# A change to a kernel

A Trainium2 kernel in raw Bass. Each change is traced through the code before it is run; then its result is given, and at the end why.

## The inputs

From the reference program:

~~~python
kernel_name = 'mk_seq_preln_d2_jaxref_r8_10c911'
~~~

The reference program's inputs, by name, type and shape:

~~~text
L0_attn_x: float32 [16, 512, 128]
L0_attn_Wq: float32 [128, 128]
L0_attn_Wk: float32 [128, 128]
L0_attn_Wv: float32 [128, 128]
L0_ffn_w_gate: int32 [384, 128]
L0_ffn_w_up: int32 [384, 128]
L0_ffn_w_down: int32 [128, 384]
L1_attn_mask: int32 [2, 256]
L1_attn_Wq: float32 [128, 128]
L1_attn_Wk: float32 [128, 128]
L1_attn_Wv: float32 [128, 128]
L1_attn_gq: float32 [8]
L1_attn_bq: float32 [8]
L1_attn_gk: float32 [8]
L1_attn_bk: float32 [8]
L1_attn_Wo: float32 [128, 128]
L1_attn_bo: float32 [128]
L1_ffn_norm_w: float32 [128]
L1_ffn_router_w: float32 [128, 8]
L1_ffn_w1: float32 [8, 128, 256]
L1_ffn_w3: float32 [8, 128, 256]
L1_ffn_w2: float32 [8, 256, 128]
~~~

## The kernel

This version passes the check below. Parts that the changes do not touch are left out, as marked.

~~~python
from contextlib import ExitStack
import concourse.bass as bass
from concourse import mybir
F32 = mybir.dt.float32
BF16 = mybir.dt.bfloat16
I32 = mybir.dt.int32
U32 = mybir.dt.uint32
ALU = mybir.AluOpType
ACT = mybir.ActivationFunctionType
X_AXIS = mybir.AxisListType.X
P = 128
BATCHES, SEQ, DIM = 16, 512, 128
TILES = SEQ // P
HEADS, HD = 16, 8
QUADS = HEADS // 4
STEPS = BATCHES * QUADS
SLOT = 64
MCOL = 48
HIDDEN = 384
EXPERTS, FF, LOOPS = 8, 256, 2
NEG = -1e30
RSQRT_SEED = float(0x5F3759DF)
def at_least(eng, sem, count, most=None):
    if isinstance(count, int):
        if most is not None:
            count = min(count, most)
        if count <= 0:
            return
    eng.wait_ge(sem, count)
def within(v, end):
    return not isinstance(v, int) or 0 <= v < end
class Chain:
    def __init__(self, eng, sem, start):
        self.eng, self.sem, self.start, self.n = eng, sem, start, 0
    def link(self, ins):
        self.n += 1
        ins.then_inc(self.sem, 1)
        self.eng.wait_ge(self.sem, self.start + self.n)
RSQRT_LINKS = 9
def rsqrt_seed(c, y, v):
    c.link(c.eng.tensor_scalar(y.bitcast(I32), v.bitcast(I32), -0.5, RSQRT_SEED, ALU.mult, ALU.add))
def newton(c, y, v, t):
    e = c.eng
    c.link(e.tensor_tensor(t, y, y, ALU.mult))
    c.link(e.scalar_tensor_tensor(t, v, -0.5, t, ALU.mult, ALU.mult))
    return e.scalar_tensor_tensor(y, t, 1.5, y, ALU.add, ALU.mult)
def rsqrt(c, y, v, t):
    rsqrt_seed(c, y, v)
    for k in range(2):
        c.link(newton(c, y, v, t))
    return newton(c, y, v, t)
MOMENT_LINKS = 4
LN_LINKS = MOMENT_LINKS + 1 + RSQRT_LINKS + 1
def tile_of(t, i):
    return t[:, bass.ds(i, 1), :].rearrange("p a d -> p (a d)")
class Norm:
    def __init__(self, sb):
        self.stats = sb("stats", [P, TILES, 6], F32)
        self.mean = sb("mean", [P, TILES], F32)
        self.diff = sb("diff", [P, TILES], F32)
        self.m2 = sb("m2", [P, TILES], F32)
# ... lines 62 to 72 stand in the diff
        c.link(e.tensor_tensor(self.diff[:, :], even, odd, ALU.subtract))
        e.tensor_scalar(self.mean[:, :], self.mean[:, :], 0.5, None, ALU.mult)
# ... lines 75 to 89 stand in the diff
        rawi = ctx.enter_context(nc.sbuf_tensor("rawi", [P, len(ints), P], I32))
        rawf = ctx.enter_context(nc.sbuf_tensor("rawf", [P, len(ints), P], F32))
        ps = ctx.enter_context(nc.psum_tensor("ps_setup", [P, 2, 512], F32))
        def sem(name):
            return ctx.enter_context(nc.semaphore(name))
        x_in, w_in, small_in, const, scaled, turned, taken = (
            sem(s) for s in ("x_in", "w_in", "small_in", "const", "scaled", "turned", "taken"))
        n_mats = len(mats) + len(ints)
        dests = [d for d, _ in mats] + [d for d, _ in ints]
        block = ctx.enter_context(nc.Block())
        @block.sync
        def _(sp):
            for k, (_, src) in enumerate(mats):
                sp.dma_start(raw[:, k, :], src).then_inc(w_in, 16)
            for k, (_, src) in enumerate(ints):
                sp.dma_start(rawi[:, k, :], src).then_inc(w_in, 16)
# ... lines 106 to 109 left out
        def _(act):
            for dst, src in w["small"]:
                act.dma_start(dst, src).then_inc(small_in, 16)
            act.wait_ge(small_in, 16 * len(w["small"]))
        @block.gpsimd
        def _(pool):
            for m in (w["ident"], w["identb"], w["mask_qk"], w["mask_kq"]):
                last = pool.memset(m[:, :], 0.0)
            last.then_inc(const, 1)
            pool.wait_ge(const, 1)
            for m in (w["ident"], w["identb"]):
                last = pool.affine_select(out=m[:, :], in_=m[:, :], compare_op=ALU.not_equal, fill=1.0, base=0,
                                          pattern=[[-1, P]], channel_multiplier=1)
            last.then_inc(const, 1)
# ... lines 124 to 133 left out
        def _(pe):
            pe.wait_ge(const, 2)
            pe.wait_ge(w_in, 16 * n_mats)
            for k in range(n_mats):
# ... lines 138 to 141 left out
                src = raw[:, k, :] if k < len(mats) else rawf[:, k - len(mats), :]
                pe.transpose(ps[:, k % 2, 0:P], src, w["ident"][:, :]).then_inc(turned, 1)
        @block.vector
        def _(dve):
            dve.wait_ge(w_in, 16 * n_mats)
            dve.tensor_scalar(rawf[:, :, :], rawi[:, :, :], 1.0 / 127.0, None, ALU.mult).then_inc(scaled, 1)
            for k, dst in enumerate(dests):
                dve.wait_ge(turned, k + 1)
                dve.tensor_copy(dst, ps[:, k % 2, 0:P]).then_inc(taken, 1)
            dve.wait_ge(taken, n_mats)
def attention(nc, tag, x, w, causal):
    scale = 1.0 if causal else float(DIM) ** -0.5
    with ExitStack() as ctx:
# ... lines 155 to 158 left out
        ps = ctx.enter_context(nc.psum_tensor(tag + "ps", [P, 8, 512], F32))
        S1, S2, T, O, OX, A = (0, 1), (2, 3), 4, 5, 6, 7
        psT = ps[:, T, :].bitcast(BF16).rearrange("p (a t) -> p a t", a=2)
        psOX = ps[:, OX, :].rearrange("p (t j c) -> p t j c", t=TILES, j=4)
        psA = ps[:, A, :]
        norm = Norm(sb)
        xn = sb("xn", [P, TILES, DIM], F32)
        xnT = sb("xnT", [P, SEQ], F32)
        qk = sb("qk", [P, 2, SEQ], F32)
        rest = sb("rest", [P, 2, SEQ], F32)
        parts = sb("parts", [P, 2, 2, TILES, HEADS, SLOT], BF16)
        vv = sb("vv", [P, 2, TILES, HEADS, 32], F32)
        KT = sb("KT", [P, 4, 2, SEQ], BF16)
        Q1 = sb("Q1", [P, 2, 4, SEQ], BF16)
        Q2 = sb("Q2", [P, 2, 4, SEQ], BF16)
# ... lines 174 to 179 left out
        ao = sb("ao", [P, 2, TILES, DIM], F32)
        if causal:
            gsum = sb("gsum", [P, 2 * TILES * HEADS], F32)
            gvar = sb("gvar", [P, 2 * TILES * HEADS], F32)
            grs = sb("grs", [P, 2 * TILES * HEADS], F32)
            gtmp = sb("gtmp", [P, 2 * TILES * HEADS], F32)
# ... lines 186 to 189 left out
        xn_ready = sem("xn_ready")
        a_made = sem("a_made")
        a_used = sem("a_used")
        h_cast, m_cast, parts_ready = sem("h_cast"), sem("m_cast"), sem("parts_ready")
        rest_m, rest_l = sem("rest_m"), sem("rest_l")
        t1_made, t1_used = sem("t1_made"), sem("t1_used")
        t2_made, t2_used = sem("t2_made"), sem("t2_used")
        s1_made, s1_used = sem("s1_made"), sem("s1_used")
        s2_made, exp_done = sem("s2_made"), sem("exp_done")
# ... lines 199 to 201 left out
        ln_chain, fin_chain, m_chain = sem("ln_chain"), sem("fin_chain"), sem("m_chain")
        if causal:
            head_chain, pool_chain = sem("head_chain"), sem("pool_chain")
            mean_ready, centred, squared, rstd_ready, qk_ready = (
                sem(s) for s in ("mean_ready", "centred", "squared", "rstd_ready", "qk_ready"))
            g_made, g_used = sem("g_made"), sem("g_used")
        FILLS = 4
        HEAD_LINKS = 3 + RSQRT_LINKS
        POOL_LINKS = 2
        ALL_FILLS = FILLS * BATCHES
        def run(eng, step):
            for n in range(-6, 8):
                step(n // 8, n % 8)
            with eng.Fori(1, STEPS // 8 - 1) as g:
                for r in range(8):
                    step(g, r)
            for n in range(STEPS - 8, STEPS + 5):
                step(n // 8, n % 8)
        def width(i):
            return P * (i + 1) if causal else SEQ
        def first(i):
            return P * i if causal else 0
        block = ctx.enter_context(nc.Block())
        @block.tensor
        def _(pe):
            pe.wait_ge(zeroed, 2)
            def step(g, r):
                n, b, qd = 8 * g + r, 2 * g + r // 4, r % 4
                def s1(u):
                    j, i = u // 4, u % 4
                    if u % 8 == 0:
                        at_least(pe, t1_used, 2 * n + 1 + u // 8)
                    at_least(pe, s1_used, 16 * n + u - 1)
                    mm = pe.matmul(ps[:, S1[u % 2], 0:width(i)], Q1[:, r % 2, j, i * P:(i + 1) * P],
                                   KT[:, r % 4, j // 2, 0:width(i)], start=True, stop=not causal)
                    if causal:
# ... lines 238 to 240 left out
                def s2(u):
                    j, i = u // 4, u % 4
                    if u == 0:
                        at_least(pe, t2_used, n - 1)
                    at_least(pe, exp_done, 16 * (n - 2) + u - 1)
                    mm = pe.matmul(ps[:, S2[u % 2], first(i):SEQ], KT[:, (r - 2) % 4, j // 2, i * P:(i + 1) * P],
                                   Q2[:, r % 2, j, first(i):SEQ], start=True, stop=not causal)
                    if causal:
                        mm = pe.matmul(ps[:, S2[u % 2], i * P:(i + 1) * P], w["identb"][:, :],
                                       w["mask_kq"][:, :], start=False, stop=True)
                    mm.then_inc(s2_made, 1)
                def av(k):
                    kt, j = k // 4, k % 4
                    if k == 0:
                        at_least(pe, exp_done, 16 * (n - 2))
                        at_least(pe, ot_ready, n - 3)
                        if (r - 3) % 4 == 0:
                            at_least(pe, a_used, FILLS * (2 * g + (r - 3) // 4 + 1))
# ... lines 259 to 264 left out
                def t1(pair, k):
                    if k == 0:
                        at_least(pe, t1_used, 2 * (n + 1) + pair)
                        at_least(pe, t2_used, n - 1 + pair, STEPS)
                        if pair == 0 and (r + 1) % 4 == 0:
                            at_least(pe, parts_ready, 2 * (2 * g + (r + 1) // 4 + 1))
                    par, q0 = ((r + 1) // 4) % 2, 4 * ((r + 1) % 4) + 2 * pair
                    which = 1 - k // 2
                    for t in (2 * (k % 2), 2 * (k % 2) + 1):
                        hs = parts[:, par, which, t, q0:q0 + 2, :].rearrange("p h c -> p (h c)")
                        mm = pe.transpose(psT[:, which, t * P:(t + 1) * P], hs, w["identb"][:, :])
                    if k == 3:
                        mm.then_inc(t1_made, 1)
                def t2(k):
                    if k == 0:
                        at_least(pe, m_ready, n)
                        at_least(pe, t1_used, 2 * (n + 1) + 1, 2 * STEPS)
                        at_least(pe, t2_used, n - 1)
                    par, q0 = ((r - 1) // 4) % 2, 4 * ((r - 1) % 4) + 2 * (k // 2)
                    for t in (2 * (k % 2), 2 * (k % 2) + 1):
                        hs = parts[:, par, 0, t, q0:q0 + 2, :].rearrange("p h c -> p (h c)")
                        mm = pe.transpose(psT[:, k // 2, t * P:(t + 1) * P], hs, w["identb"][:, :])
                    if k == 3:
                        mm.then_inc(t2_made, 1)
                def ox():
                    at_least(pe, ot_ready, n - 3)
                    at_least(pe, fin_chain, 2 * (n - 4))
                    for t in range(TILES):
                        mm = pe.transpose(ps[:, OX, t * P:(t + 1) * P], OT[:, r % 2, t * P:(t + 1) * P],
                                          w["ident"][:, :])
                    mm.then_inc(ox_made, 1)
                def bank_a(batch, k, src, weights):
                    at_least(pe, a_used, FILLS * batch + k)
                    if causal and k == 3:
                        at_least(pe, g_used, 2 * (b - 1), 2 * BATCHES)
                    for t in range(TILES):
                        if weights is None:
                            mm = pe.transpose(psA[:, t * P:(t + 1) * P], src[:, t, :], w["ident"][:, :])
                        else:
                            mm = pe.matmul(psA[:, t * P:(t + 1) * P], src[:, t * P:(t + 1) * P], weights[:, :],
                                           start=True, stop=True)
                    mm.then_inc(a_made, 1)
                for u in range(16):
                    if within(n, STEPS):
                        s1(u)
                    if within(n - 2, STEPS):
                        s2(u)
# ... lines 312 to 323 stand in the diff
                        if u == 0:
                            at_least(pe, fin_chain, 8 * (b - 1))
                            at_least(pe, a_used, FILLS * (b + 1) + 3, ALL_FILLS)
                            for t in range(TILES):
                                mm = pe.transpose(psA[:, t * P:(t + 1) * P], ao[:, (r // 4) % 2, t, :],
                                                  w["ident"][:, :])
                            mm.then_inc(g_made, 1)
                        if u == 4:
# ... lines 332 to 336 left out
                    if qd == 3 and within(b + 1, BATCHES) and u == 1:
                        bank_a(b + 1, 3, xnT, w["wv"])
                    if qd == 3 and within(b + 2, BATCHES):
                        if u == 5:
                            at_least(pe, xn_ready, b + 3)
                            bank_a(b + 2, 0, xn, None)
                        if u == 9:
                            bank_a(b + 2, 1, xnT, w["wq"])
                        if u == 12:
                            bank_a(b + 2, 2, xnT, w["wk"])
            run(pe, step)
        @block.scalar
        def _(act):
            act.wait_ge(zeroed, 2)
# ... lines 351 to 363 stand in the diff
                    at_least(act, av_done, n - 3)
                    at_least(act, ox_made, n - 5)
                    act.activation(OT[:, r % 2, :], ps[:, O, :], ACT.Copy).then_inc(ot_ready, 1)
                for u in range(16):
                    if within(n - 2, STEPS):
                        j, i = u // 4, u % 4
                        if u == 0:
                            at_least(act, av_done, n - 3)
# ... lines 372 to 400 stand in the diff
                            act.activation(vv[:, 1 - par, :, :, 0:HD].rearrange("p t h e -> p (t h) e"),
                                           psA.rearrange("p (g e) -> p g e", e=HD), ACT.Copy).then_inc(a_used, 1)
                    if qd == 3 and within(b + 2, BATCHES):
                        for k, u0, dst in ((0, 6, xnT[:, :]), (1, 10, qk[:, 0, :]), (2, 13, qk[:, 1, :])):
                            if u == u0:
                                at_least(act, a_made, FILLS * (b + 2) + k + 1)
                                act.activation(dst, psA, ACT.Copy).then_inc(a_used, 1)
            run(act, step)
        @block.vector
        def _(dve):
            dve.memset(Q1[:, :, :, :].rearrange("p a j t -> p (a j t)").bitcast(U32), 0)
            dve.memset(Q2[:, :, :, :].rearrange("p a j t -> p (a j t)").bitcast(U32), 0)
            dve.memset(vv[:, :, :, :, :], 0.0).then_inc(vv_zeroed, 1)
            dve.wait_ge(vv_zeroed, 1)
            dve.memset(vv[:, :, :, :, HD], 1.0).then_inc(zeroed, 1)
            dve.wait_ge(zeroed, 2)
# ... lines 417 to 427 stand in the diff
                        if u == 0:
                            at_least(dve, m_ready, n - 1)
# ... lines 430 to 444 stand in the diff
                        c.link(dve.reciprocal(rec[:, :, :], psOX[:, :, :, HD]))
# ... lines 446 to 495 stand in the diff
            pool.memset(parts[:, :, :, :, :, :].rearrange("p a q t h c -> p (a q t h c)").bitcast(U32), 0)\
                .then_inc(parts_zeroed, 1)
            pool.memset(nought[:, :, :], 0.0)
            pool.wait_ge(parts_zeroed, 1)
            for a in range(2):
                ones = parts[:, a, 1, :, :, MCOL:MCOL + 3].rearrange("p t h c -> p (t h) c")
                last = pool.memset(ones, 1.0)
            last.then_inc(zeroed, 1)
            pool.wait_ge(zeroed, 2)
            def step(g, r):
                n, b, qd = 8 * g + r, 2 * g + r // 4, r % 4
                par = (r // 4) % 2
                now = parts[:, 1 - par, :, :, :, :].rearrange("p a t h (s e) -> p a (t h) s e", e=HD)
                groups = qk[:, :, :].rearrange("p a (g e) -> p (a g) e", e=HD)
                c = Chain(pool, pool_chain, POOL_LINKS * (b + 1)) if causal else None
                def each_head(t):
                    return t[:, :].unsqueeze(2).to_broadcast([P, 2 * TILES * HEADS, HD])
                def each_group(t, a):
                    return t[:, a, :].unsqueeze(1).to_broadcast([P, TILES * HEADS, HD])
                def halves(t, a):
                    return t[:, a, :].rearrange("p (g e) -> p g e", e=HD)
                if causal and within(b + 1, BATCHES):
# ... lines 518 to 527 stand in the diff
                        for a in range(2):
                            last = pool.tensor_tensor(halves(qk, a), halves(qk, a), each_group(w["offset"], a), ALU.add)
                        last.then_inc(qk_ready, 1)
                if qd == 2 and within(b + 1, BATCHES):
                    at_least(pool, h_cast, 3 * (b + 2))
                    for a in range(2):
                        last = pool.tensor_tensor(halves(rest, a), halves(qk, a), now[:, a, :, 0, :], ALU.subtract)
                    last.then_inc(rest_m, 1)
                    at_least(pool, m_cast, 2 * (b + 2))
                    for a, place in ((0, 3), (1, 1)):
                        last = pool.tensor_tensor(halves(rest, a), halves(rest, a), now[:, a, :, place, :], ALU.subtract)
                    last.then_inc(rest_l, 1)
                if within(n, STEPS):
                    c = Chain(pool, m_chain, 4 * n)
                    cols = parts[:, par, 0, :, 4 * qd:4 * qd + 4, :]
                    value = nmax[:, r % 2, :, :]
                    at_least(pool, s1_used, 16 * (n + 1))
                    for k in range(3):
                        part = pool.tensor_tensor(cols[:, :, :, MCOL + k], value, nought[:, :, :], ALU.add)
                        if k == 2:
                            part.then_inc(m_ready, 1)
                            break
                        c.link(part)
# ... lines 551 to 553 left out
def swiglu_int(nc, x, w):
    CH = HIDDEN // P
    with ExitStack() as ctx:
# ... lines 557 to 560 left out
        ps = ctx.enter_context(nc.psum_tensor("ffn_ps", [P, 8, 512], F32))
        T, G, U, D = 0, (1, 2), (3, 4), (5, 6)
        norm = Norm(sb)
        xn = sb("xn", [P, TILES, DIM], F32)
# ... lines 565 to 567 left out
        xn_ready, t_made, t_used = sem("xn_ready"), sem("t_made"), sem("t_used")
        g_made, sg_ready, h_ready = sem("g_made"), sem("sg_ready"), sem("h_ready")
        d_made, x_added, ln_chain = sem("d_made"), sem("x_added"), sem("ln_chain")
        def run(eng, step):
            for b in range(-2, 2):
                step(b // 2, b % 2)
            with eng.Fori(1, BATCHES // 2 - 1) as g:
                for r in range(2):
                    step(g, r)
            for b in range(BATCHES - 2, BATCHES + 1):
# ... lines 578 to 580 left out
        def _(pe):
            def step(g, r):
                b = 2 * g + r
                for c in range(CH):
                    if within(b, BATCHES):
# ... lines 586 to 592 left out
                    if c == 0 and within(b - 1, BATCHES):
# ... lines 594 to 600 left out
                    if c == 1 and within(b + 1, BATCHES):
                        at_least(pe, xn_ready, b + 2)
                        at_least(pe, t_used, b + 1)
                        for t in range(TILES):
                            mm = pe.transpose(ps[:, T, t * P:(t + 1) * P], xn[:, t, :], w["ident"][:, :])
# ... lines 606 to 608 left out
        def _(act):
            def step(g, r):
                b = 2 * g + r
                for c in range(CH):
                    if within(b, BATCHES):
# ... lines 614 to 617 left out
                    if c == 1 and within(b + 1, BATCHES):
                        at_least(act, t_made, b + 2)
                        at_least(act, g_made, CH * b)
                        act.activation(xnT[:, 1 - r, :], ps[:, T, :], ACT.Copy).then_inc(t_used, 1)
            run(act, step)
        @block.vector
        def _(dve):
            def step(g, r):
                b = 2 * g + r
                if within(b + 1, BATCHES):
                    c = Chain(dve, ln_chain, LN_LINKS * (b + 1))
                    at_least(dve, t_made, b + 1)
                    norm.layernorm(c, lambda i: xn[:, i, :], x, b + 1).then_inc(xn_ready, 1)
                for c in range(CH):
                    if within(b, BATCHES):
# ... lines 633 to 636 left out
                        dve.tensor_tensor(hT[:, r, c, :], ps[:, U[k], :], sg[:, k, :], ALU.mult).then_inc(h_ready, 1)
                    if c == 1 and within(b - 1, BATCHES):
                        at_least(dve, d_made, b)
                        xs = x[:, bass.ds(4 * (b - 1), TILES), :]
                        dve.tensor_tensor(xs, xs, ps[:, D[1 - r], :].rearrange("p (t d) -> p t d", d=DIM), ALU.add)\
                           .then_inc(x_added, 1)
            run(dve, step)
def experts(nc, x, z, w, tri, ins, out):
    HB = BATCHES // 2
    HT = HB * TILES
    CAP = (HT + 1) * P
    SLOT_TILES = 2 * HT + EXPERTS
    ITERS = HB // 2
    IT = HT // ITERS
    TPI = SLOT_TILES // ITERS
    UNITS = 2 * LOOPS
    RING = 6
    LAG = 3
    assert TPI % RING == 0 and TPI % 2 == 0
    with ExitStack() as ctx:
# ... lines 657 to 662 left out
        ps = ctx.enter_context(nc.psum_tensor("moe_ps", [P, 8, 512], F32))
        GU, X, H, Y, T, R = (0, 1), 2, 3, 4, 5, 7
        psT = ps[:, T:T + 2, :].rearrange("p a n -> p (a n)")
# ... lines 666 to 682 left out
        mean, diff, m2, var, rstd, tmp, ms = (
            sb(name, [P, IT], F32) for name in ("mean", "diff", "m2", "var", "rstd", "rtmp", "ms"))
        yg = sb("yg", [P, 2, IT, DIM], F32)
        zn = sb("zn", [P, IT, DIM], F32)
        xn = sb("xn", [P, IT, DIM], F32)
        xnT = sb("xnT", [P, IT * P], F32)
        lg, sh, sh2, pr, key, at = (
            sb(name, [P, IT, EXPERTS], F32) for name in ("lg", "sh", "sh2", "pr", "key", "at"))
        mx, tot, both, best = (sb(name, [P, IT], F32) for name in ("mx", "tot", "both", "best"))
# ... lines 692 to 712 left out
        pair = sb("pair", [P, EXPERTS, EXPERTS], F32)
# ... lines 714 to 733 left out
        gat_ready, xn_ready, t_made, t_used = sem("gat_ready"), sem("xn_ready"), sem("t_made"), sem("t_used")
# ... lines 735 to 739 left out
        def run(ph, eng, step):
            step(0)
            with eng.Fori(1, ITERS - 1) as j:
# ... lines 743 to 774 left out
        def _(pe):
            pe.wait_ge(const, 3)
            pe.wait_ge(w_in, 16 * (2 + EXPERTS))
            for ph in range(-1, UNITS + 1):
                expert = {}
                def load(j, i):
                    unit, at = (ph, TPI * j + i - 1) if ph < UNITS else (ph - 1, SLOT_TILES + i - 1)
                    return pe.value_load(expert_of[0:1, unit % 2, bass.ds(LAG + at, 1)],
# ... lines 783 to 814 left out
                def step(j):
                    for i in range(TPI):
                        if 0 <= ph < UNITS:
                            tile(j, i)
                        for stage in stages(ph, j, i) if ph + 1 < UNITS else []:
                            q = ITERS * (ph + 1) + j
                            if stage == 10:
                                at_least(pe, xn_ready, q + 1)
                                at_least(pe, t_used, 2 * q)
                                for t in range(IT):
                                    mm = pe.transpose(psT[:, t * P:(t + 1) * P], xn[:, t, :], w["ident"][:, :])
# ... lines 826 to 834 left out
                            if stage == 14:
                                at_least(pe, sel_ready, q + 1)
                                pe.matmul(psK, upper[:, :], selb[:, :, :], start=True, stop=False)
                                for t in range(IT):
                                    mm = pe.matmul(psK[:, t + 1:, :], ones[:, :],
                                                   selb[:, t, :].unsqueeze(1).to_broadcast([P, IT - t, EXPERTS]),
# ... lines 841 to 848 left out
        def _(act):
            for ph in range(-1, UNITS + 1):
                def tile(j, i):
                    n, end = SLOT_TILES * ph + TPI * j + i, SLOT_TILES * UNITS
                    if within(n, end):
                        at_least(act, x_turned, n + 1)
                        at_least(act, gu_made, n - 1)
                        act.activation(xinT[:, i % 2, :], ps[:, X, 0:P], ACT.Copy, scale=w["norm_w"][:, 0:1])\
# ... lines 857 to 861 left out
                    if within(n - 2, end):
                        at_least(act, h_turned, n - 1)
                        at_least(act, y_made, n - 4)
                        act.activation(hT[:, i % 2, :], ps[:, H, 0:FF], ACT.Copy).then_inc(h_copied, 1)
# ... lines 866 to 875 left out
                def step(j):
                    for i in range(TPI):
                        if 0 <= ph < UNITS:
                            tile(j, i)
                        for stage in stages(ph, j, i) if ph + 1 < UNITS else []:
                            q = ITERS * (ph + 1) + j
                            if stage == 10:
                                at_least(act, r_made, q)
                                for a in range(2):
                                    at_least(act, t_made, 2 * q + a + 1)
                                    act.activation(xnT[:, 4 * P * a:4 * P * (a + 1)], ps[:, T + a, :], ACT.Copy,
# ... lines 887 to 909 left out
        def _(pool):
# ... lines 911 to 919 left out
            for ph in range(-1, UNITS + 1):
# ... lines 921 to 926 left out
                def gather(j):
# ... lines 928 to 930 left out
                    pool.tensor_tensor(spare[:, 0:1], nought[:, 0:1], nought[:, 0:1], ALU.add).then_inc(gather_go, 1)
# ... lines 932 to 936 left out
                def scatter(j):
# ... lines 938 to 940 left out
                    pool.tensor_tensor(spare[:, 1:2], nought[:, 0:1], nought[:, 0:1], ALU.add).then_inc(scatter_go, 1)
                    for k in range(2):
                        for t in range(IT):
                            pool.indirect_dma_start(rows_in[(ph + 1) % 2],
                                                    bass.IndirectOffsetOnAxis(ap=scat_idx[:, k, t:t + 1], axis=0),
                                                    xn[:, t, :], None).then_inc(scattered, 16)
# ... lines 947 to 955 left out
        def _(dve):
# ... lines 957 to 964 left out
            def side_links(ph):
                if ph + 1 >= UNITS:
                    return 2
                return (2 if ph >= 1 else LN_LINKS + 1) + MOMENT_LINKS + 2 + RSQRT_LINKS + 1 + 20
            for ph in range(-1, UNITS + 1):
                half = (ph + 1) % 2
                links_before = ITERS * sum(side_links(k) for k in range(-1, ph))
                def tile(j, i):
                    n, end = SLOT_TILES * ph + TPI * j + i, SLOT_TILES * UNITS
                    if within(n - 1, end):
# ... lines 975 to 977 left out
                        dve.tensor_tensor(h[:, k, :], ps[:, GU[k], FF:2 * FF], sg[:, k, :], ALU.mult).then_inc(h_ready, 1)
# ... lines 979 to 987 left out
                def gather_index(j):
                    dve.tensor_scalar(gval[:, :, :], keep_w[:, half, :, tiles_at(j)], 1.0, None, ALU.mult)
                    dve.tensor_copy(gat_idx[:, :, :], keep_at[:, half, :, tiles_at(j)]).then_inc(gat_ready, 1)
                    at_least(dve, gat_ready, ITERS * (ph - 1) + j + 1)
                def add_rows(c, j, k, t0):
                    for t in range(t0, t0 + IT // 2):
                        old = tile_of(z, HT * half + IT * j + t) if k == 0 else zn[:, t, :]
                        last = dve.scalar_tensor_tensor(zn[:, t, :], yg[:, k, t, :], gval[:, k, t:t + 1], old,
                                                        ALU.mult, ALU.add)
                    return last
                def bn(src):
                    for t in range(IT):
                        last = dve.bn_stats(stats[:, t, :], src(t))
                    return last
                def moments(c):
                    even, odd = stats[:, :, 1], stats[:, :, 4]
                    dve.tensor_tensor(mean[:, :], even, odd, ALU.add)
                    dve.tensor_tensor(m2[:, :], stats[:, :, 2], stats[:, :, 5], ALU.add)
                    c.link(dve.tensor_tensor(diff[:, :], even, odd, ALU.subtract))
                    dve.tensor_scalar(mean[:, :], mean[:, :], 0.5, None, ALU.mult)
                    dve.tensor_scalar(m2[:, :], m2[:, :], 1.0 / DIM, None, ALU.mult)
                    c.link(dve.scalar_tensor_tensor(diff[:, :], diff[:, :], 0.25, diff[:, :], ALU.mult, ALU.mult))
                    c.link(dve.tensor_tensor(var[:, :], m2[:, :], diff[:, :], ALU.add))
                def over(t):
                    return t[:, :].unsqueeze(2).to_broadcast([P, IT, EXPERTS])
                def each_tile(t, n=IT):
                    return t.unsqueeze(1).to_broadcast([P, n, EXPERTS])
                def choose(c, k, scores, top):
                    c.link(dve.tensor_tensor(key[:, :, :], scores, over(top), ALU.is_equal))
                    c.link(dve.tensor_tensor(key[:, :, :], key[:, :, :], each_tile(falling[:, :]), ALU.mult))
                    c.link(dve.tensor_reduce(best[:, :], key[:, :, :], X_AXIS, ALU.max))
                    c.link(dve.tensor_tensor(sel[:, k, :, :], key[:, :, :], over(best), ALU.is_equal))
                def side(c, j, stage):
                    q = ITERS * (ph + 1) + j
                    gathers, routes = ph >= 1, ph + 1 < UNITS
                    if gathers:
# ... lines 1024 to 1034 left out
                        if stage == 4 and not routes:
                            xs = x[:, bass.ds(HT * half + IT * j, IT), :]
                            dve.tensor_tensor(xs, xs, zn[:, :, :], ALU.add).then_inc(x_done, 1)
                            at_least(dve, x_done, ITERS * (ph - UNITS + 1) + j + 1)
                    else:
# ... lines 1040 to 1050 left out
                        if stage == 4:
                            for t in range(IT):
                                last = dve.tensor_scalar(zn[:, t, :], tile_of(x, HT * half + IT * j + t),
# ... lines 1054 to 1070 left out
                    if stage == 9:
                        at_least(dve, scattered, 16 * 2 * IT * q)
                        for t in range(IT):
                            last = dve.tensor_scalar(xn[:, t, :], zn[:, t, :], rstd[:, t:t + 1], None, ALU.mult)
                        last.then_inc(xn_ready, 1)
# ... lines 1076 to 1080 left out
                    if stage == 12:
# ... lines 1082 to 1085 left out
                        dve.tensor_reduce(second[:, :], sh2[:, :, :], X_AXIS, ALU.max).then_inc(second_ready, 1)
# ... lines 1087 to 1108 left out
                    if stage == 16:
# ... lines 1110 to 1113 left out
                        dve.tensor_copy(keep_at[:, half, :, tiles_at(j)], atw[:, :, :]).then_inc(scat_ready, 1)
                        at_least(dve, scat_ready, q + 1)
                def make_tables(u):
                    par = u % 2
# ... lines 1118 to 1152 left out
                    dve.tensor_tensor(where, where, moved_by[:, :], ALU.add).then_inc(tables, 1)
# ... lines 1154 to 1231 left out
~~~

## The check

Each version is built for the chip and then run in the instruction-level simulator with its race detector on. The run must end, and the outputs must be finite and agree with the reference within bounds. A version can fail by a data race, a semaphore race, a deadlock, NaN or inf, wrong values, a read of memory that it has not written, or a refusal by the build. The simulator fills memory that was never written with NaN and refuses most reads of bytes that still belong to an earlier tile.

## Change 1, to the kernel above

~~~diff
--- before.py
+++ after.py
@@ -62,11 +62,12 @@
         self.var = sb("var", [P, TILES], F32)
         self.rstd = sb("rstd", [P, TILES], F32)
         self.tmp = sb("rtmp", [P, TILES], F32)
-    def moments(self, c, src):
-        e = c.eng
+    def stats_of(self, e, src):
         for i in range(TILES):
             last = e.bn_stats(self.stats[:, i, :], src(i))
-        c.link(last)
+        return last
+    def from_stats(self, c):
+        e = c.eng
         even, odd = self.stats[:, :, 1], self.stats[:, :, 4]
         e.tensor_tensor(self.mean[:, :], even, odd, ALU.add)
         e.tensor_tensor(self.m2[:, :], self.stats[:, :, 2], self.stats[:, :, 5], ALU.add)
@@ -75,15 +76,17 @@
         e.tensor_scalar(self.m2[:, :], self.m2[:, :], 1.0 / DIM, None, ALU.mult)
         c.link(e.scalar_tensor_tensor(self.diff[:, :], self.diff[:, :], 0.25, self.diff[:, :], ALU.mult, ALU.mult))
         c.link(e.tensor_tensor(self.var[:, :], self.m2[:, :], self.diff[:, :], ALU.add))
-    def layernorm(self, c, dst, x, b):
-        e = c.eng
-        self.moments(c, lambda i: tile_of(x, 4 * b + i))
-        c.link(e.tensor_scalar(self.var[:, :], self.var[:, :], 1e-5, None, ALU.add))
-        c.link(rsqrt(c, self.rstd[:, :], self.var[:, :], self.tmp[:, :]))
+    def apply(self, e, dst, x, b):
         for i in range(TILES):
             last = e.tensor_scalar(dst(i), tile_of(x, 4 * b + i),
                                    self.mean[:, i:i + 1], self.rstd[:, i:i + 1], ALU.subtract, ALU.mult)
         return last
+    def layernorm(self, c, dst, x, b):
+        c.link(self.stats_of(c.eng, lambda i: tile_of(x, 4 * b + i)))
+        self.from_stats(c)
+        c.link(c.eng.tensor_scalar(self.var[:, :], self.var[:, :], 1e-5, None, ALU.add))
+        c.link(rsqrt(c, self.rstd[:, :], self.var[:, :], self.tmp[:, :]))
+        return self.apply(c.eng, dst, x, b)
 def setup(nc, sems, x_dram, x, w, mats, ints, tri):
     with ExitStack() as ctx:
         raw = ctx.enter_context(nc.sbuf_tensor("raw", [P, len(mats), P], F32))
@@ -312,12 +315,13 @@
                     if within(n - 3, STEPS):
                         for k in {0: (), 1: (), 2: (0, 1), 3: (2, 3)}.get(u, (u,)):
                             av(k)
-                    if within(n + 1, STEPS) and u < 4:
-                        t1(0, u)
-                    if within(n + 1, STEPS) and 11 <= u < 15:
-                        t1(1, u - 11)
-                    if within(n - 1, STEPS) and 5 <= u < 9:
-                        t2(u - 5)
+                    for k in range(4):
+                        if within(n + 1, STEPS) and u == 1:
+                            t1(0, k)
+                        if within(n - 1, STEPS) and u == 5:
+                            t2(k)
+                        if within(n + 1, STEPS) and u == 10:
+                            t1(1, k)
                     if within(n - 4, STEPS) and u == 4:
                         ox()
                     if causal and qd == 0 and within(b - 2, BATCHES):
@@ -351,13 +355,13 @@
             def step(g, r):
                 n, b, qd = 8 * g + r, 2 * g + r // 4, r % 4
                 par = (r // 4) % 2
-                def cast_k(batch, part, sem_):
+                def cast_k(part, sem_, piece):
                     kp = parts[:, 1 - par, 1, :, :, :].rearrange("p t h (s e) -> p (t h) s e", e=HD)
                     src = (qk if part == 0 else rest)[:, 1, :].rearrange("p (g e) -> p g e", e=HD)
-                    if part < 2:
+                    if part < 2 and piece == 0:
                         act.activation(kp[:, :, part:part + 4:3, :], src.unsqueeze(2).to_broadcast([P, 64, 2, HD]),
                                        ACT.Copy).then_inc(sem_, 1)
-                    if part != 1:
+                    if part != 1 and piece == 1:
                         at = 5 if part == 0 else 2
                         act.activation(kp[:, :, at, :], src, ACT.Copy).then_inc(sem_, 1)
                 if within(n - 4, STEPS):
@@ -372,29 +376,32 @@
                         at_least(act, s2_made, 16 * (n - 2) + u + 1)
                         act.activation(PT[:, r % 2, i, j, first(i):SEQ], ps[:, S2[u % 2], first(i):SEQ], ACT.Exp,
                                        scale=scale).then_inc(exp_done, 1)
-                    if within(n - 1, STEPS) and u == 8:
+                    if within(n - 1, STEPS) and 6 <= u < 10:
+                        j = u - 6
+                        half = slice(64 * (j % 2), 64 * (j % 2) + 64)
                         at_least(act, t2_made, n)
-                        for j in range(4):
-                            half = slice(64 * (j % 2), 64 * (j % 2) + 64)
-                            last = act.activation(Q2[half, (r - 1) % 2, j, :], psT[half, j // 2, :], ACT.Copy)
-                        last.then_inc(t2_used, 1)
+                        last = act.activation(Q2[half, (r - 1) % 2, j, :], psT[half, j // 2, :], ACT.Copy)
+                        if j == 3:
+                            last.then_inc(t2_used, 1)
                     if causal and qd == 0:
                         if within(b - 2, BATCHES) and u == 1:
                             at_least(act, g_made, 2 * (b - 2) + 1)
                             act.activation(aoT[:, :], psA, ACT.Copy).then_inc(g_used, 1)
-                        if within(b + 1, BATCHES) and u == 6:
+                        if within(b + 1, BATCHES) and u in (11, 12):
                             at_least(act, centred, b + 2)
-                            act.activation(rest[:, :, :], qk[:, :, :], ACT.Square).then_inc(squared, 1)
+                            act.activation(rest[:, u - 11, :], qk[:, u - 11, :], ACT.Square).then_inc(squared, 1)
                     if within(b + 1, BATCHES):
                         if qd == 1 and u == 12:
                             at_least(act, qk_ready if causal else a_used, (b + 2) if causal else FILLS * (b + 1) + 3)
-                            cast_k(b + 1, 0, h_cast)
+                            cast_k(0, h_cast, 0)
+                        if qd == 1 and u == 13:
+                            cast_k(0, h_cast, 1)
                         if qd == 2 and u == 5:
                             at_least(act, rest_m, b + 2)
-                            cast_k(b + 1, 1, m_cast)
+                            cast_k(1, m_cast, 0)
                         if qd == 2 and u == 12:
                             at_least(act, rest_l, b + 2)
-                            cast_k(b + 1, 2, parts_ready)
+                            cast_k(2, parts_ready, 1)
                         if qd == 3 and u == 2:
                             at_least(act, a_made, FILLS * (b + 1) + 4)
                             at_least(act, av_done, n - 3)
@@ -417,11 +424,16 @@
             def step(g, r):
                 n, b, qd = 8 * g + r, 2 * g + r // 4, r % 4
                 par = (r // 4) % 2
-                def cast_q(part):
+                def cast_q(part, piece):
                     qp = parts[:, 1 - par, 0, :, :, :].rearrange("p t h (s e) -> p (t h) s e", e=HD)
                     src = (qk if part == 0 else rest)[:, 0, :].rearrange("p (g e) -> p g e", e=HD)
                     at, k = ((0, 3), (3, 2), (5, 1))[part]
-                    return dve.tensor_copy(qp[:, :, at:at + k, :], src.unsqueeze(2).to_broadcast([P, 64, k, HD]))
+                    g = slice(32 * piece, 32 * piece + 32)
+                    return dve.tensor_copy(qp[:, g, at:at + k, :], src[:, g, :].unsqueeze(2).to_broadcast([P, 32, k, HD]))
+                if causal and qd == 0 and within(b + 1, BATCHES):
+                    head = Chain(dve, head_chain, HEAD_LINKS * (b + 1))
+                if qd == 2 and within(b + 2, BATCHES):
+                    ln = Chain(dve, ln_chain, LN_LINKS * (b + 2))
                 for u in range(16):
                     if within(n, STEPS):
                         j, i = u // 4, u % 4
@@ -430,15 +442,18 @@
                         at_least(dve, s1_made, 16 * n + u + 1)
                         dve.tensor_reduce(nmax[:, r % 2, i, j:j + 1], ps[:, S1[u % 2], 0:width(i)], X_AXIS, ALU.max,
                                           negate=True).then_inc(s1_used, 1)
-                    if within(n + 1, STEPS) and u in (3, 14):
-                        pair = u // 14
+                    if within(n + 1, STEPS) and u in (2, 3, 4, 11, 12, 13):
+                        pair, piece = u // 11, (u - 2) % 9
+                        slot = (r + 1) % 2
                         at_least(dve, t1_made, 2 * (n + 1) + pair + 1)
-                        if pair == 0:
-                            at_least(dve, s2_made, 16 * (n - 2))
-                        slot = (r + 1) % 2
-                        dve.tensor_copy(KT[:, (r + 1) % 4, pair, :], psT[:, 1, :])
-                        dve.tensor_copy(Q1[0:64, slot, 2 * pair, :], psT[0:64, 0, :])
-                        dve.tensor_copy(Q1[64:P, slot, 2 * pair + 1, :], psT[64:P, 0, :]).then_inc(t1_used, 1)
+                        if piece == 0:
+                            if pair == 0:
+                                at_least(dve, s2_made, 16 * (n - 2))
+                            dve.tensor_copy(KT[:, (r + 1) % 4, pair, :], psT[:, 1, :])
+                        if piece == 1:
+                            dve.tensor_copy(Q1[0:64, slot, 2 * pair, :], psT[0:64, 0, :])
+                        if piece == 2:
+                            dve.tensor_copy(Q1[64:P, slot, 2 * pair + 1, :], psT[64:P, 0, :]).then_inc(t1_used, 1)
                     if within(n - 4, STEPS) and u == 6:
                         c = Chain(dve, fin_chain, 2 * (n - 4))
                         at_least(dve, ox_made, n - 3)
@@ -446,50 +461,79 @@
                         dst = ao[:, 1 - par, :, 32 * qd:32 * qd + 32].rearrange("p t (j e) -> p t j e", e=HD)
                         c.link(dve.tensor_tensor(dst, psOX[:, :, :, 0:HD],
                                                  rec[:, :, :].unsqueeze(3).to_broadcast([P, TILES, 4, HD]), ALU.mult))
+                    if within(n - 4, STEPS) and u == 8 and not causal:
                         xs = x[:, bass.ds(4 * (b - 1), TILES), 32 * qd:32 * qd + 32]
-                        if not causal:
-                            dve.tensor_tensor(xs, xs, ao[:, 1 - par, :, 32 * qd:32 * qd + 32], ALU.add)
+                        dve.tensor_tensor(xs, xs, ao[:, 1 - par, :, 32 * qd:32 * qd + 32], ALU.add)
                     if causal and qd == 0:
                         if within(b - 2, BATCHES) and u == 5:
                             at_least(dve, g_made, 2 * (b - 2) + 2)
                             dve.tensor_tensor(proj[:, :, :], psA.rearrange("p (t d) -> p t d", d=DIM),
                                               w["bo"][:, :].unsqueeze(1).to_broadcast([P, TILES, DIM]), ALU.add)\
                                .then_inc(g_used, 1)
+                        if within(b - 2, BATCHES) and u == 7:
                             at_least(dve, g_used, 2 * (b - 2) + 2)
                             xs = x[:, bass.ds(4 * (b - 2), TILES), :]
                             dve.tensor_tensor(xs, xs, proj[:, :, :], ALU.add)
                     if causal and qd == 0 and within(b + 1, BATCHES):
-                        c = Chain(dve, head_chain, HEAD_LINKS * (b + 1))
+                        def sums(dst, src, a):
+                            return dve.tensor_reduce(dst[:, 64 * a:64 * a + 64],
+                                                     src[:, a, :].rearrange("p (g e) -> p g e", e=HD), X_AXIS, ALU.add)
                         if u == 0:
                             at_least(dve, a_used, FILLS * (b + 1) + 3)
-                            c.link(dve.tensor_reduce(gsum[:, :], qk[:, :, :].rearrange("p a (g e) -> p (a g) e", e=HD),
-                                                     X_AXIS, ALU.add))
+                            sums(gsum, qk, 0)
+                        if u == 1:
+                            head.link(sums(gsum, qk, 1))
                             dve.tensor_scalar(gsum[:, :], gsum[:, :], 1.0 / HD, None, ALU.mult).then_inc(mean_ready, 1)
-                        if u == 9:
-                            c.n = 1
-                            at_least(dve, squared, b + 2)
-                            c.link(dve.tensor_reduce(gvar[:, :], rest[:, :, :].rearrange("p a (g e) -> p (a g) e", e=HD),
-                                                     X_AXIS, ALU.add))
-                            c.link(dve.tensor_scalar(gvar[:, :], gvar[:, :], 1.0 / HD, 1e-5, ALU.mult, ALU.add))
-                            rsqrt(c, grs[:, :], gvar[:, :], gtmp[:, :]).then_inc(rstd_ready, 1)
-                            assert c.n == HEAD_LINKS
+                        if u == 12:
+                            at_least(dve, squared, 2 * (b + 1) + 1)
+                            sums(gvar, rest, 0)
+                        if u == 13:
+                            at_least(dve, squared, 2 * (b + 1) + 2)
+                            head.link(sums(gvar, rest, 1))
+                        if u == 14:
+                            head.link(dve.tensor_scalar(gvar[:, :], gvar[:, :], 1.0 / HD, 1e-5, ALU.mult, ALU.add))
+                            rsqrt_seed(head, grs[:, :], gvar[:, :])
+                    if causal and qd == 1 and within(b + 1, BATCHES):
+                        if u == 0:
+                            head = Chain(dve, head_chain, HEAD_LINKS * (b + 1))
+                            head.n = 4
+                        if u in (0, 1):
+                            head.link(newton(head, grs[:, :], gvar[:, :], gtmp[:, :]))
+                        if u == 2:
+                            newton(head, grs[:, :], gvar[:, :], gtmp[:, :]).then_inc(rstd_ready, 1)
+                            assert head.n == HEAD_LINKS
                     if within(b + 1, BATCHES):
-                        if qd == 1 and u == 12:
+                        if qd == 1 and u == 14:
                             at_least(dve, qk_ready if causal else a_used, (b + 2) if causal else FILLS * (b + 1) + 3)
                             at_least(dve, t2_made, 4 * b)
                             dve.memset(parts[:, 1 - par, 0, :, :, MCOL:MCOL + 3].rearrange("p t h c -> p (t h) c"), 0.0)
-                            cast_q(0).then_inc(h_cast, 1)
+                            cast_q(0, 0)
+                        if qd == 1 and u == 15:
+                            cast_q(0, 1).then_inc(h_cast, 1)
                         if qd == 2 and u == 5:
                             at_least(dve, rest_m, b + 2)
-                            cast_q(1).then_inc(m_cast, 1)
-                        if qd == 2 and u == 12:
+                            cast_q(1, 0)
+                        if qd == 2 and u == 6:
+                            cast_q(1, 1).then_inc(m_cast, 1)
+                        if qd == 2 and u == 14:
                             at_least(dve, rest_l, b + 2)
-                            cast_q(2).then_inc(parts_ready, 1)
-                    if qd == 2 and u == 8 and within(b + 2, BATCHES):
-                        c = Chain(dve, ln_chain, LN_LINKS * (b + 2))
-                        at_least(dve, a_made, FILLS * (b + 1) + 1)
-                        norm.layernorm(c, lambda i: xn[:, i, :], x, b + 2).then_inc(xn_ready, 1)
-                        assert c.n == LN_LINKS
+                            cast_q(2, 0)
+                        if qd == 2 and u == 15:
+                            cast_q(2, 1).then_inc(parts_ready, 1)
+                    if qd == 2 and within(b + 2, BATCHES):
+                        if u == 0:
+                            at_least(dve, a_made, FILLS * (b + 1) + 1)
+                            ln.link(norm.stats_of(dve, lambda i: tile_of(x, 4 * (b + 2) + i)))
+                        if u == 1:
+                            norm.from_stats(ln)
+                            ln.link(dve.tensor_scalar(norm.var[:, :], norm.var[:, :], 1e-5, None, ALU.add))
+                            rsqrt_seed(ln, norm.rstd[:, :], norm.var[:, :])
+                        if u in (7, 9):
+                            ln.link(newton(ln, norm.rstd[:, :], norm.var[:, :], norm.tmp[:, :]))
+                        if u == 10:
+                            ln.link(newton(ln, norm.rstd[:, :], norm.var[:, :], norm.tmp[:, :]))
+                            norm.apply(dve, lambda i: xn[:, i, :], x, b + 2).then_inc(xn_ready, 1)
+                            assert ln.n == LN_LINKS
             run(dve, step)
         @block.gpsimd
         def _(pool):
@@ -518,10 +562,9 @@
                     if qd == 0:
                         at_least(pool, mean_ready, b + 2)
                         pool.tensor_tensor(groups, groups, each_head(gsum), ALU.subtract).then_inc(centred, 1)
+                    if qd == 1:
                         at_least(pool, rstd_ready, b + 2)
                         c.link(pool.tensor_tensor(groups, groups, each_head(grs), ALU.mult))
-                    if qd == 1:
-                        c.n = 1
                         for a in range(2):
                             last = pool.tensor_tensor(halves(qk, a), halves(qk, a), each_group(w["gain"], a), ALU.mult)
                         c.link(last)
~~~

### Trace

1. Hunks in diff order.
 - `Norm`: `moments`/`layernorm` become `stats_of`, `from_stats`, `apply`, `layernorm`.
 - PE: `t1(0)`, `t2`, `t1(1)` become bursts of four at u=1, 5, 10 (bank T; `t1_made`, `t2_made`).
 - ACT: `cast_k` takes a piece.
 - ACT: the Q2 copies spread over u=6..9 (`t2_used`); the squares split into u=11, 12 (`rest`, `squared`); the `h_cast` pieces go at u=12, 13.
 - DVE: `cast_q` is halved over groups; `head` and `ln` chains are created per step.
 - DVE: the KT/Q1 copies spread over u=2..4 and 11..13 (`t1_used`).
 - DVE: the x adds move to u=8 and u=7; the group statistics spread over qd 0 and qd 1; the casts and layernorm spread out.
 - Pool: the `grs` multiply moves from qd 0 to qd 1.

2. Chain counts. `newton` links 2 and returns a third instruction. LN: stats 1, `from_stats` 3 (total 4), epsilon 5, seed 6, newtons at u=7 and 9 reach 9 and 12, inner links at u=10 reach 14, outer link 15. `LN_LINKS` = 4+1+9+1 = 15, so the assert holds. Head: gsum 1, gvar 2, scaling 3, seed 4; qd 1 sets `head.n = 4`, then 7, 10, 12. `HEAD_LINKS` = 3+9 = 12. The last newton increments `rstd_ready`, not the chain, as the count requires. `swiglu_int` still gets the same 15 less the last. First trip: n=-6 gives g=-1, r=2, b=-2, qd=2, LN start 0; n=-4 gives b=-1, qd=0, head start 0. Both agree.

3. Do the unlinked halves leave a read without a wait? `sums(gsum, qk, 0)` has no increment; `head.link(sums(gsum, qk, 1))` follows it on DVE, and the scaling reads after that wait. The Trainium skill's ScalarE/VectorE/GpSimdE queue statement is strict FIFO, and the skill warns that a same-engine read needs a semaphore; here one on a later instruction of the same FIFO is waited on, the form `stats_of` also uses for four `bn_stats`. `gvar` is the same at u=12, 13. `grs` is seeded by a link before qd 1 reads it. `norm.mean` is followed by many links before `apply`.

4. Bank T, a middle step n. `t1(0)` at PE u=1 waits `t1_used >= 2(n+1)` and `t2_used >= n-1`, both from step n-1 (DVE u=13, ACT u=9). DVE reads it at u=2, 3, 4; only piece 2 increments `t1_used`, giving 2(n+1)+1. `t2` at u=5 waits exactly that. ACT reads at u=6..9, and only j==3 increments, giving `t2_used` = n. `t1(1)` at u=10 waits `t2_used >= n-1+1 = n` and `t1_used >= 2(n+1)+1`. DVE reads at 11..13. Thus PE, ACT and DVE never share bank T. At n=-1 the waits are 0, 1 and 0; at n=0 no t2 exists and `t1(1)` asks 0; at n=64 the cap 2*STEPS = 128 applies. The piece arithmetic: u=11, 12, 13 gives (u-2)%9 = 0, 1, 2 and pair 1.

5. Does the tighter placing cycle? PE u=10 waits for ACT u=9, which needs s2(9), issued by PE at u=9. PE u=5 waits for DVE u=4, which needs s1(4), issued at PE u=4. DVE u=2 needs t1 from PE u=1; s1(2) only needs DVE u=0. DVE u=11 needs PE u=10; s1(12) needs `s1_used` 16n+11, i.e. DVE u=10. No backward edge appears.

6. KT and Q1/Q2 reuse. KT slot (n+1)%4 held item n-3; `at_least(dve, s2_made, 16 * (n - 2))` covers its last s2, before piece 0, and the Q1 pieces follow later. Q1's old item n-1 was read by s1 in step n-1; DVE at u=3 has seen `s1_made` of 16n+4. Q2 slot held item n-3, read in PE step n-1; `t2_made >= n` comes from PE's later work in step n. PE's s2 of item n-1 waits `t2_used >= n` one step on. All ordered.

7. The head in qd 0. DVE u=0 waits `a_used`, then u=1 gives `mean_ready` b+2 after both halves of `qk` were read. Pool subtracts and raises `centred`; this precedes Pool's own wait on `s1_used` in that step. ACT squares at u=11, 12, so `squared` reaches 2(b+1)+1 and +2; DVE waits those values at u=12, 13 (first trip 1 and 2). ACT u=12 needs s2(12), PE u=12, DVE u=10: no cycle. Does the ACT write of `rest` meet the DVE's late `cast_q(2, 1)` read from the previous qd 2 at u=15? `centred` follows `mean_ready`, which is a later DVE instruction, so the read is behind it.

8. Pool in qd 1. `c` is remade each step with start 2(b+1); both links now fall in one step, reaching 2, so dropping `c.n = 1` is right. Reading `qk` after Pool's own subtraction crosses cores or not, but `rstd_ready` lies behind `squared`, behind `centred`. DVE delivers `rstd_ready` at qd 1 u=2; Pool's earlier wait is only for step n-1. `qk_ready` then serves ACT u=12 and DVE u=14. DVE's next `grs` write follows its own `qk_ready` wait.

9. Cast counts. `cast_k(0)` increments at piece 0 and piece 1, `cast_q(0, 1)` once: 3, against `3 * (b + 2)`. `cast_k(1, m_cast, 0)` one plus `cast_q` one: 2. `cast_k(2, parts_ready, 1)` one (part 2 passes `part != 1`) plus one: 2, which PE waits at qd 3 u=1 as 2(b+2). Columns for K: 0, 3, 5; 1, 4; 2. For Q: 0..2, 3..4, 5. All unchanged, and the group slices 0:32 and 32:64 cover 64. The overwritten Q half of `parts` is behind `t2_made >= 4b`, all items of batch b-1.

10. Chain and data for the rest. `xn` is written at u=10 behind `a_made >= 4(b+1)+1`, waited at u=0; PE reads at qd 3 after `xn_ready` b+3. The x add at u=8 follows the fin links of u=6, so `ao` is complete; the u=7 add keeps its `g_used` wait. Only DVE touches these x tiles, and the layernorm reads tiles of b+2 rather than b-1 or b-2. Names: `g` inside `cast_q` is local; ACT's reassigned `j` is not read after; `last` is bound at each u.

11. Does something still call the removed `moments` method? `experts` prints its own local `moments(c)` and its own `mean`, `diff`, `m2`; the lines between are left out. The printed users of `Norm` call `layernorm`.

12. No fault was found. The riskiest new access is the ACT read of bank T over four u steps before PE refills it; `at_least(pe, t2_used, n - 1 + pair, STEPS)` closes it. The forecast is that the check will be passed.

Verdict before the run: it passes the check (chance of passing: 90 in 100).

### Result

The version passed the check.

## Why change 1 passed

A near version failed with a data race:

~~~text
PsumBankConflict: PSUM bank conflict (core 0): DVE READ(l0_ps) and the earlier PE WRITE(l0_ps) both use PSUM bank 4, partitions 0-31, and nothing orders them: the earlier instruction is PE instruction #40 and engine DVE is only synchronized with PE instructions through #32.
Prior Instruction I-230 :  PE Matmult out=[dt.bfloat16@l0_ps_set+4480:[[8192, 128], [1, 128]]] in=[dt.bfloat16@identb_set:[[128, 128], [1, 128]], dt.bfloat16@l0_parts_set+3072:[[16384, 128], [1, 128]]] start_tensor_calc=True stop_tensor_calc=True is_transpose=True tile_size=(128, 128) tile_position=(0, 0)  update:S[l0_t1_made]++1
[cut]
~~~

From that version to this one (the hunks that bear on the fault; 3 others are left out):

~~~diff
--- before.py
+++ after.py
@@ -277,5 +277,5 @@
                         hs = parts[:, par, which, t, q0:q0 + 2, :].rearrange("p h c -> p (h c)")
                         mm = pe.transpose(psT[:, which, t * P:(t + 1) * P], hs, w["identb"][:, :])
-                    if k % 2 == 1:
+                    if k == 3:
                         mm.then_inc(t1_made, 1)
                 def t2(k):
@@ -316,12 +316,10 @@
                         for k in {0: (), 1: (), 2: (0, 1), 3: (2, 3)}.get(u, (u,)):
                             av(k)
-                    for k in {1: (0, 1), 2: (2, 3)}.get(u, ()):
-                        if within(n + 1, STEPS):
+                    for k in range(4):
+                        if within(n + 1, STEPS) and u == 1:
                             t1(0, k)
-                    for k in {5: (0, 1), 6: (2, 3)}.get(u, ()):
-                        if within(n - 1, STEPS):
+                        if within(n - 1, STEPS) and u == 5:
                             t2(k)
-                    for k in {10: (0, 1), 11: (2, 3)}.get(u, ()):
-                        if within(n + 1, STEPS):
+                        if within(n + 1, STEPS) and u == 10:
                             t1(1, k)
                     if within(n - 4, STEPS) and u == 4:
@@ -448,5 +446,5 @@
                         pair, piece = u // 11, (u - 2) % 9
                         slot = (r + 1) % 2
-                        at_least(dve, t1_made, 4 * (n + 1) + 2 * pair + (2 if piece else 1))
+                        at_least(dve, t1_made, 2 * (n + 1) + pair + 1)
                         if piece == 0:
                             if pair == 0:
~~~

The tightest place is PSUM bank `T` = 4, which holds both halves of `psT`. For `t1`, `which = 1 - k // 2` sends k 0 and 1 to half 1 (K) and k 2 and 3 to half 0 (Q). DVE piece 0 copies half 1 into `KT`. Separate columns do not help: the message and the Trainium skill's PSUM page both count a conflict by bank and partitions.

The passing version issues all four k together at u=1 or u=10 and increments once, under `if k == 3:`. DVE waits `2 * (n + 1) + pair + 1`, so no read starts before the bank's last transpose. In the other direction, the `t1_used` and `t2_used` waits hold PE off until the readers finish.

The near version incremented at `k % 2 == 1` and issued k 2 and 3 one u later. Piece 0 waited only for the first increment. The named write, PE #40, lies at +4480, which is 4096 + 384: half 0, t=3, so k=3. Its input at +3072 is `par` 0, `which` 0, t=3, head 0, hence pair 0 of the item with n+1 = 0. DVE was synchronized only through #32. The reader is likely the piece 0 copy; the printed part does not show that instruction. The skill gives such a conflict as `PSUM_COLLISION` on the chip (not run).

The trace in hindsight. The forecast was right. Step 4 decided it, but only half: it traced the refill waits on `t1_used` and `t2_used`. It concluded "never share bank T" without quoting the `k == 3` increment or the `t1_made` wait, the direction in which the near version failed. Step 12's closing line, on `t2_used`, likewise guards only refill.

Step 2 is false in "the same 15 less the last": `layernorm` makes all 15 links (1+3+1+9+1) and returns an `apply` outside them. Step 4 is false in "At n=-1 the waits are 0, 1 and 0": `t1(1)` asks `t2_used` for n = -1, which returns at once.

The pass settles, in the simulator, step 3's unlinked halves and step 5's absence of a cycle. Step 11 rested partly on left-out lines, and its last sentence is false for `attention`: after the change it calls `stats_of`, `from_stats` and `apply`, and only `swiglu_int` is printed calling `layernorm`. No printed user calls the removed `moments` method.

To carry over. When transposes into one PSUM bank and the same partitions are split or regrouped, check that the semaphore value the reader awaits comes after the last write to that bank that no wait holds off until the reader finishes, not only after the half it reads.
